# A change to a kernel

A Trainium2 kernel in raw Bass. Each change is traced through the code before it is run; then its result is given, and at the end why.

## The inputs

From the reference program:

~~~python
kernel_name = 'mk_recurrent_d2_jaxref_r8_923da4'
~~~

The reference program's inputs, by name, type and shape:

~~~text
L0_attn_x: float32 [16, 256, 128]
L0_attn_conv_w: float32 [128, 1, 4]
L0_attn_conv_b: float32 [128]
L0_attn_W_r: float32 [128, 128]
L0_attn_b_r: float32 [128]
L0_attn_W_i: float32 [128, 128]
L0_attn_b_i: float32 [128]
L0_attn_log_a: float32 [128]
L0_attn_W_out: float32 [128, 128]
L0_attn_gamma: float32 [128]
L0_ffn_ln1_g: float32 [128]
L0_ffn_ln1_b: float32 [128]
L0_ffn_w_qkv: float32 [128, 384]
L0_ffn_b_qkv: float32 [384]
L0_ffn_w_o: float32 [128, 128]
L0_ffn_b_o: float32 [128]
L0_ffn_ln2_g: float32 [128]
L0_ffn_ln2_b: float32 [128]
L0_ffn_gate_w: float32 [128, 8]
L0_ffn_gate_b: float32 [8]
L0_ffn_W1: float32 [8, 128, 512]
L0_ffn_b1: float32 [8, 512]
L0_ffn_W2: float32 [8, 512, 128]
L0_ffn_b2: float32 [8, 128]
L1_attn_qkv_w: float32 [384, 128]
L1_attn_q_norm_w: float32 [8]
L1_attn_q_norm_b: float32 [8]
L1_attn_k_norm_w: float32 [8]
L1_attn_k_norm_b: float32 [8]
L1_attn_proj_w: float32 [128, 128]
L1_attn_proj_b: float32 [128]
L1_ffn_w_gate: float32 [352, 128]
L1_ffn_w_up: float32 [352, 128]
L1_ffn_w_down: float32 [128, 352]
~~~

## The kernel

This version passes the check below. Parts that the changes do not touch are left out, as marked.

~~~python
from contextlib import ExitStack
import numpy as np
import concourse.bass as bass
from concourse import mybir
F32 = mybir.dt.float32
BF16 = mybir.dt.bfloat16
I32 = mybir.dt.int32
ALU = mybir.AluOpType
ACT = mybir.ActivationFunctionType
AX = mybir.AxisListType
P = 128
D = 128
# ... lines 13 to 15 left out
TILE = 128
NT = 4
GROUP = NT * TILE
SEQS = GROUP // L
E = 8
DFF = 512
FC = DFF // P
I2 = 352
BLK = 16
NB_X = D // BLK
NB_H = I2 // BLK
# ... lines 27 to 49 left out
MORE = {n: sum(w for _, w in MORE_COLS[:i]) for i, (n, _) in enumerate(MORE_COLS)}
# ... lines 51 to 53 left out
VEC = {n: i for i, n in enumerate(VECS)}
NVEC = len(VECS)
MATS = ["W_r", "W_i", "W_out", "wq", "wk", "wv", "wo", "q1", "k1", "v1", "proj"]
MAT = {n: i for i, n in enumerate(MATS)}
ROWS_BC = ["b_o", "gamma", "proj_b"]
ROWI = {n: i for i, n in enumerate(ROWS_BC)}
class Steps:
    def __init__(self, eng, sem, start=0):
        self.eng, self.sem, self.base, self.n = eng, sem, start, 0
    def turn(self, base):
        self.base, self.n = base, 0
    def mark(self, ins):
        self.n += 1
        ins.then_inc(self.sem, 1)
    def sync(self):
        self.eng.wait_ge(self.sem, self.base + self.n)
    def link(self, ins):
        self.mark(ins)
        self.sync()
def tiles(g, n=NT):
    return bass.ds(g * NT, n)
def bc_last(t, n, w):
    return t[:, 0:n].unsqueeze(2).broadcast_to([P, n, w])
class Shared:
# ... lines 78 to 83 left out
    def sem(self, name):
        return self.nc.alloc_semaphore(self.name(name))
    def sb(self, ctx, name, shape, dt=F32):
        return ctx.enter_context(self.nc.sbuf_tensor(self.name(name), shape, dt))
    def ps(self, ctx, name, shape, dt=F32):
        return ctx.enter_context(self.nc.psum_tensor(self.name(name), shape, dt))
# ... lines 90 to 96 left out
def build(nc, x, vecs, b1v, mats, w1, w2, b2, gate_w, rows, gate_b, w4, consts, more, out):
    with ExitStack() as top:
        S = Shared(nc)
        T = x.shape[0]
        S.NG, S.NSEQ, S.NTILE, S.out = T // GROUP, T // L, T // TILE, out
        S.q_scr = [nc.dram_tensor(f"q_scratch{l}", [SLOTS, DK, H, T], BF16).ap() for l in range(2)]
        S.k_scr = [nc.dram_tensor(f"k_scratch{l}", [SLOTS, DK, H, T], BF16).ap() for l in range(2)]
        S.hn_scr = nc.dram_tensor("hn_scratch", [T, D], F32).ap()
        S.w1_dram = w1
        S.y_scr = nc.dram_tensor("y_scratch", [2 * T, D], F32).ap()
        S.x_all = S.sb(top, "x_all", [P, S.NTILE, D])
        S.y_all = S.sb(top, "y_all", [P, S.NTILE, D])
        S.s_all = S.sb(top, "s_all", [P, S.NTILE, D])
        S.v_all = S.sb(top, "v_all", [P, S.NTILE, H, VW])
        S.ks = [S.sb(top, f"ks{u}", [P, H // 2, L], BF16) for u in range(2)]
        S.qs = [S.sb(top, f"qs{u}", [P, H // 2, L], BF16) for u in range(2)]
        S.vec = S.sb(top, "vec", [P, NVEC])
        S.mat = S.sb(top, "mat", [P, len(MATS), D])
        S.row = S.sb(top, "row", [P, len(ROWS_BC), D])
        S.gb_row = S.sb(top, "gb_row", [P, E])
        cst = S.sb(top, "cst", [P, 2, P])
        S.ident, S.center = (cst[:, i, :] for i in range(2))
        S.ident_b = S.sb(top, "ident_b", [P, P], BF16)
        S.m_half = S.sb(top, "m_half", [P, 8])
        S.eps_c = S.sb(top, "eps_c", [P, 1])
        S.quarter = S.sb(top, "quarter", [P, 1])
        S.one = S.sb(top, "one", [P, 1])
        S.hb_r = S.sb(top, "hb_r", [P, 1])
        S.hb_i = S.sb(top, "hb_i", [P, 1])
        S.c4 = S.sb(top, "c4", [P, 1])
        S.wgu_t = S.sb(top, "wgu_t", [P, 2, I2])
        S.wd_t = S.sb(top, "wd_t", [P, 3, D])
        S.stats_ready = S.sem("stats_ready")
        S.x_in, S.w_in, S.w4_in, S.moe_in = (
            S.sem(n) for n in ("x_in", "w_in", "w4_in", "moe_in"))
# ... lines 132 to 165 left out
def fp4_prepare(dve, st, src, nblk, w, m, amax, rs, meanwhile={}):
    def after(step, ins=None):
        if ins is not None:
            st.mark(ins)
        if step in meanwhile:
            meanwhile[step]()
        st.sync()
    after(0)
    after(1, dve.tensor_scalar(amax[:, 0:nblk], amax[:, 0:nblk], 1.0 / 6.0, 1e-12, ALU.mult, ALU.max))
    after(2, dve.reciprocal(rs[:, 0:nblk], amax[:, 0:nblk]))
    after(3, dve.tensor_scalar(rs[:, 0:nblk], rs[:, 0:nblk], 1.0 - 2.0 ** -24, None, ALU.mult))
    after(4, dve.tensor_tensor(by_block(w), by_block(src), bc_last(rs, nblk, BLK), ALU.mult))
    after(5, dve.tensor_scalar(m.bitcast(I32), w.bitcast(I32), 0x7F800000, 0x00400000, ALU.bitwise_and,
                               ALU.bitwise_or))
    return dve.tensor_scalar(m, m, 1.5, 2.0 ** 22, ALU.max, ALU.mult)
FP4_STEPS = 6
def fp4_round(eng, st, w, m, meanwhile=lambda: None):
    st.mark(eng.tensor_tensor(w, w, m, ALU.add))
# ... lines 184 to 188 left out
def phase_setup(S, x, vecs, b1v, mats, w1, w2, b2, gate_w, rows, gate_b, w4, cst, consts, more):
    nc = S.nc
    NW = 6 * P + I2
    NWB = NW // BLK
    N_LOADS = 11
    with ExitStack() as ctx:
# ... lines 195 to 199 left out
        rsc = S.sb(ctx, "rsc", [P, NWB])
# ... lines 201 to 207 left out
        p_gate = S.ps(ctx, "p_gate", [P, 4, E])
# ... lines 209 to 218 left out
        def _(sp):
            sp.dma_start(w4_sb[:], w4).then_inc(S.w4_in, 16)
            sp.dma_start(cst[:], consts.rearrange("p (i n) -> p i n", n=P)).then_inc(S.w_in, 16)
            sp.dma_start(S.x_all[:], x.rearrange("(t p) c -> p t c", p=P)).then_inc(S.x_in, 16)
# ... lines 223 to 226 left out
        def _(act):
# ... lines 228 to 239 left out
            act.activation(lna[:, 0:1], S.v("log_a"), ACT.Exp, scale=-1.0).then_inc(exp_ready, 1)
            st = Steps(act, steps_act)
            st.mark(act.mul(S.hb_r[:], S.v("b_r"), 0.5))
            st.mark(act.mul(S.hb_i[:], S.v("b_i"), 0.5))
            st.mark(act.copy(S.ident_b[:], S.ident))
            act.wait_ge(base_ready, 1)
            st.link(act.activation(lna[:, 3:4], lna[:, 2:3], ACT.Ln))
            st.mark(act.mul(S.c4[:], lna[:, 3:4], 4.0))
# ... lines 248 to 251 left out
            for i in range(2):
                act.copy(S.wgu_t[:, i, :], tp[i][:, 0:I2]).then_inc(moved, 1)
            for i, (_, n) in enumerate(K_CHUNKS):
# ... lines 255 to 266 left out
        def _(dve):
            st = Steps(dve, steps_dve)
            dve.wait_ge(S.w4_in, 16)
            st.mark(fp4_largest(dve, w4_sb[:], NWB, amax))
            st.link(fp4_prepare(dve, st, w4_sb[:], NWB, w4n[:], w4m[:], amax, rsc))
# ... lines 272 to 278 left out
            dve.tensor_copy(S.before_b[:], S.more[:, MORE["before"]:MORE["before"] + P])
            dve.wait_ge(gate_done, 1)
            dve.tensor_copy(S.gcol[:], p_gate[:, 0, :]).then_inc(gcol_ready, 1)
            dve.tensor_copy(S.wo_g[:, 0:D], S.m("wo")).then_inc(wo_ready, 1)
            dve.tensor_tensor(S.gshift[:], p_gate[:, 1, :], S.gb_row[:], ALU.add).then_inc(shift_ready, 1)
            dve.wait_ge(fold_done, 1)
            dve.tensor_copy(S.wo_g[:, D:ROW], p_gate[:, 2, :]).then_inc(wo_ready, 1)
            dve.tensor_copy(S.xbias_g[:], p_gate[:, 3, :]).then_inc(bias_ready, 1)
# ... lines 287 to 300 left out
        def _(pe):
            pe.wait_ge(S.w_in, 16 * N_LOADS)
            for i, name in enumerate(("q1", "k1")):
# ... lines 304 to 306 left out
            for i in range(2):
                for j, (lo, n) in enumerate(K_CHUNKS):
                    col = (3 * i + j) * P
                    pe.transpose(tp[i][:, lo:lo + n], w4q[0:n, col:col + P], S.ident[0:n, 0:n])
            for j, (lo, n) in enumerate(K_CHUNKS):
# ... lines 312 to 314 left out
            pe.matmul(p_gate[:, 0, :], S.more[:, MORE["centre_d"]:MORE["centre_d"] + P], gw[:], start=True, stop=True)
            pe.matmul(p_gate[:, 1, :], S.v("ln2_b").broadcast_to([P, P]), S.gw_sb[:], start=True, stop=True
# ... lines 317 to 319 left out
            pe.matmul(p_gate[:, 2, :], S.more[:, MORE["wo_t"]:MORE["wo_t"] + P], S.gcol[:], start=True, stop=True)
            pe.matmul(p_gate[:, 3, :], S.v("b_o").broadcast_to([P, P]), S.gcol[:], start=True, stop=True
# ... lines 322 to 324 left out
def norm_stats(dve, st, src, stats, mv, ve, eps, stats_ready):
# ... lines 326 to 328 left out
    dve.sem_inc(stats_ready, 1)
# ... lines 330 to 342 left out
def store_all_parts(sp, S, layer, parts, ready, stored):
    def store(g, u):
        cols = bass.ds(g * GROUP, GROUP)
        for part in range(3):
            sp.wait_ge(ready[part], g + 1)
            n, at = 3 - part, SLOT_OF[part]
            sp.dma_start(S.k_scr[layer][at:at + n, :, :, cols].rearrange("s d h t -> (d h) s t"),
                         parts[u][:, 1, part, :].unsqueeze(1).broadcast_to([P, n, GROUP])).then_inc(stored[u], 16)
            n, at = part + 1, SLOT_OF[2 - part]
            sp.dma_start(S.q_scr[layer][at:at + n, :, :, cols].rearrange("s d h t -> (d h) s t"),
                         parts[u][:, 0, 0:n, :]).then_inc(stored[u], 16)
    with sp.Fori(0, S.NG // 2) as pair:
        for u in range(2):
            store(pair * 2 + u, u)
    for u in range(2):
        sp.wait_ge(stored[u], 16 + 16 * STORES * (S.NG // 2))
def parts_free(eng, stored, g, u):
    eng.wait_ge(stored[u], (g - u) * (16 * STORES // 2) + 16)
def phase_pre0(S):
    nc = S.nc
    NG = S.NG
    with ExitStack() as ctx:
        sb = lambda n, shape, dt=F32: S.sb(ctx, n, shape, dt)
        sem = S.sem
# ... lines 367 to 370 left out
        xn, hn, h1_t = two("xn", [P, NT, D]), sb("hn", [P, NT, D]), two("h1_t", [P, GROUP])
        parts, rest = two("parts", [P, 2, 3, GROUP], BF16), two("rest", [P, 2, GROUP])
# ... lines 373 to 375 left out
        names = ("var_ready", "rstd_x_ready", "rstd_h_ready", "xn_ready", "xn_turned", "xnt_ready", "xn_kept", "hn_ready",
                 "hn_turned", "ht_ready", "gates_in", "gates_kept", "qkv_done", "part1_ready", "rest_ready",
                 "part2_ready", "parts_ready", "v_kept")
        (var_ready, rstd_x_ready, rstd_h_ready, xn_ready, xn_turned, xnt_ready, xn_kept, hn_ready, hn_turned, ht_ready,
         gates_in, gates_kept, qkv_done, part1_ready, rest_ready, part2_ready, parts_ready, v_kept) = (
            sem(n) for n in names)
        stored = [sem("stored0"), sem("stored1")]
# ... lines 383 to 385 left out
        def xn_t(g):
            return S.s_all[:, now(g), :].rearrange("p n c -> p (n c)")
        @block.sync
        def _(sp):
            for u in range(2):
                sp.sem_inc(stored[u], 16)
            store_all_parts(sp, S, 0, parts, (part1_ready, part2_ready, parts_ready), stored)
        @block.gpsimd
        def _(pool):
# ... lines 395 to 419 left out
            for t in range(NG + 1):
                if t + 2 < NG:
                    scales(t + 2)
                if t + 1 < NG:
# ... lines 424 to 427 left out
        def _(dve):
            st = Steps(dve, steps_dve)
            def statistics(g):
                u = g % 2
                for n in range(NT):
                    last = dve.bn_stats(stats[:, n, :], S.x_all[:, g * NT + n, :])
# ... lines 434 to 441 left out
            def normalised(g):
# ... lines 443 to 448 left out
                for n in range(NT):
                    last = dve.tensor_scalar(xn[u][:, n, :], S.x_all[:, g * NT + n, :], mv[u][:, n, 0:1],
                                             rstd_x[u][:, n:n + 1], ALU.subtract, ALU.mult)
                last.then_inc(xn_ready, 1)
            def left_over(g):
# ... lines 454 to 457 left out
                for i, (ps, bias) in enumerate(((p_q[u], "b_q"), (p_k[u], "b_k"))):
# ... lines 459 to 468 left out
            for t in range(NG + 1):
                if t + 1 < NG:
                    normalised(t + 1)
                if t + 2 < NG:
# ... lines 473 to 477 left out
        def _(act):
            def second_norm(g):
# ... lines 480 to 484 left out
                for n in range(NT):
                    last = act.activation(hn[:, n, :], xn[u][:, n, :], ACT.Copy, scale=rstd_h[u][:, n:n + 1])
                last.then_inc(hn_ready, 1)
            def turned(g):
# ... lines 489 to 494 left out
                act.activation(h1_t[u][:], p_hn[:], ACT.Identity, bias=S.v("ln1_b"), scale=S.v("ln1_g")
                               ).then_inc(ht_ready, 1)
            def first_part(g):
                u = g % 2
                act.wait_ge(qkv_done, g + 1)
                parts_free(act, stored, g, u)
# ... lines 501 to 510 left out
            for t in range(NG + 1):
                if t + 1 < NG:
# ... lines 513 to 515 left out
                if t + 1 < NG:
# ... lines 517 to 520 left out
        def _(pe):
            def turn(g):
# ... lines 523 to 530 left out
                if g:
                    pe.wait_ge(ht_ready, g)
                for n in range(NT):
                    last = pe.transpose(p_hn[:, n * P:(n + 1) * P], hn[:, n, :], S.ident)
                last.then_inc(hn_turned, 1)
            def gate_columns(g):
# ... lines 537 to 539 left out
                for n in range(NT):
                    last = pe.matmul(p_g[:, n * E:(n + 1) * E], S.s_all[:, g * NT + n, :], S.gcol[:],
                                     start=True, stop=True)
                last.then_inc(gates_in, 1)
            def qkv(g):
                u = g % 2
                pe.wait_ge(ht_ready, g + 1)
# ... lines 547 to 557 left out
            for t in range(NG):
                if t + 1 < NG:
# ... lines 560 to 562 left out
def phase_attention(S, layer):
# ... lines 564 to 566 left out
    with ExitStack() as ctx:
        sb = lambda n, shape, dt=F32: S.sb(ctx, n, shape, dt)
        sem = S.sem
# ... lines 570 to 593 left out
        if layer == 0:
            stats, mv, ve, rstd = sb("stats", [P, 2, 6]), sb("mv", [P, 2, 2]), sb("ve", [P, 2]), sb("rstd", [P, 2])
            hn = [sb(f"hn{u}", [P, 2, D]) for u in range(2)]
# ... lines 597 to 620 left out
        def base(b, kind):
            return 0 if kind == "first" else BASE0 if kind == "start" else BASE1 + (b - 1) * len(SEQ)
        def bank_of(kind, u, i):
            before = {"first": 0, "start": BASE0, "middle": BASE1 + (1 - u) * len(SEQ), "last": BASE1}[kind]
# ... lines 625 to 639 left out
        USES = {"first": FIRST, "start": SEQ0, "middle": SEQ, "last": LAST}
# ... lines 641 to 643 left out
        def _(sp):
            def load(b, u, half):
                quarter = HALF // 2
                cols = bass.ds(b * L, L)
                for scr, dst in ((S.k_scr[layer], ks[u]), (S.q_scr[layer], qs[u])):
                    for g in range(2):
                        heads = slice(half * HALF + g * quarter, half * HALF + (g + 1) * quarter)
                        sp.dma_start(dst[g * SIDE:g * SIDE + PARTS_K, half * quarter:(half + 1) * quarter, :],
# ... lines 652 to 663 left out
            def keep_rows(c, u):
                if layer == 0:
                    sp.wait_ge(hn_ready, c + 2)
                    sp.dma_start(S.hn_scr.rearrange("(t p) c -> p t c", p=P)[:, bass.ds(2 * c, 2), :], hn[u][:]
                                 ).then_inc(hn_kept[u], 16)
            if layer == 0:
                for u in range(2):
                    sp.sem_inc(hn_kept[u], 16)
# ... lines 672 to 680 left out
            maxima_to_queries(0, 0, 0, left(0, "first", ("rows", 0)))
# ... lines 682 to 699 left out
        def _(pool):
# ... lines 701 to 714 left out
            def rows_ready(c, u, nth):
# ... lines 716 to 725 left out
                for n in range(2):
                    pool.tensor_scalar(hn[u][:, n, :], x_now[:, n, 0:D], mv[:, n, 0:1], rstd[:, n:n + 1],
# ... lines 728 to 733 left out
            split(0, 0, left(0, "first", ("max", HALF - 3)))
            split(0, 1, left(0, "first", ("max", H - 3)))
# ... lines 736 to 749 left out
        def _(dve):
            sn = Steps(dve, steps_norm)
            def consume(c, use, bk, what):
# ... lines 753 to 759 left out
                elif kind == "rows":
                    dve.wait_ge(bank_full, use + 1)
                    if not (isinstance(c, int) and c == 0):
# ... lines 763 to 766 left out
            def norm(c, use, bk, stage):
# ... lines 768 to 777 left out
                else:
# ... lines 779 to 783 left out
                    else:
                        dve.tensor_tensor(S.s_all[:, two, :], proj, S.rowbc("proj_b", 2), ALU.add
                                          ).then_inc(bank_free, 1)
            def statistics(c, x_added):
                dve.wait_ge(bank_free, x_added)
                dve.sem_inc(S.stats_ready, 1)
# ... lines 790 to 792 left out
            def variances(c):
                dve.wait_ge(stats_done, c + 1)
                dve.sem_inc(S.stats_ready, 1)
# ... lines 796 to 800 left out
            def seq(b, u, kind):
                for s, first, uses in steps(kind):
                    for i, what in enumerate(uses, first):
# ... lines 804 to 810 left out
            dve.sem_inc(bank_free, N_BANK)
            if layer == 0:
                dve.sem_inc(hn_ready, 1)
            for i, what in enumerate(FIRST):
                consume(0, i, bank_of("first", 0, i), what)
# ... lines 816 to 823 left out
        def _(act):
# ... lines 825 to 829 left out
            def seq(b, u, kind):
                for s in range(STEPS):
                    act.wait_ge(pr_free, b * STEPS + s + 1)
                    for k in range(2):
                        act.wait_ge(score_full, b * HALVES + 2 * s + k + 1)
                        act.activation(pr[s % N_PR][:, 2 * k:2 * k + 2, :], score[k][:], ACT.Exp, scale=SCALE
# ... lines 836 to 840 left out
            act.sem_inc(exp_done, 2)
            act.sem_inc(o_moved, 2)
# ... lines 843 to 845 left out
        def _(pe):
# ... lines 847 to 853 left out
            def produce(c, u, use, bk, what, stage_before=None):
# ... lines 855 to 860 left out
                elif kind == "rows":
                    pe.wait_ge(parts_ready, c * 2 + i + 1)
                    pe.sem_inc(turn_started, 1)
# ... lines 864 to 867 left out
                elif i < 2:
                    if i == 0:
                        pe.wait_ge(o_moved, 2 * c + 4)
                    for hg in range(HG):
                        last = pe.transpose(bk[:, hg * P:(hg + 1) * P], o_raw[:, hg, i * P:(i + 1) * P], S.ident)
                elif i == 2:
                    pe.sem_inc(o_turned, 1)
# ... lines 875 to 884 left out
            def scores(b, u, s, maxima):
                hg, kt = divmod(s, 2)
# ... lines 887 to 890 left out
                for k in range(2):
# ... lines 892 to 897 left out
                    for j in range(2):
                        h = hg * JT + 2 * k + j
# ... lines 900 to 907 left out
            def values(b, u, s):
                hg, kt = divmod(s, 2)
# ... lines 910 to 914 left out
                for j in range(JT):
                    last = pe.matmul(p_o[32 * j:32 * j + VW, hg, :], vs[u][:, kt, hg * JT + j, :],
                                     pr[s % N_PR][:, j, :], start=kt == 0, stop=kt == 1)
                last.then_inc(pr_free, 1)
            def seq(b, u, kind):
                for s, first, uses in steps(kind):
                    own = [(sequence_of(what, b), u if sequence_of(what, 0) == 0 else 1 - u, base(b, kind) + i,
                            bank_of(kind, u, i), what) for i, what in enumerate(uses, first) if what[0] == "max"]
                    scores(b, u, s, own)
                    for i, what in enumerate(uses, first):
# ... lines 925 to 933 left out
            pe.sem_inc(pr_free, N_PR)
            pe.sem_inc(o_turned, 1)
            pe.wait_ge(o_set, 1)
            for i, what in enumerate(FIRST):
                produce(0, 0, i, bank_of("first", 0, i), what)
# ... lines 939 to 945 left out
def phase_moe(S):
    nc = S.nc
    N = S.NTILE
    with ExitStack() as ctx:
        sb = lambda n, shape, dt=F32: S.sb(ctx, n, shape, dt)
        sem = S.sem
# ... lines 952 to 986 left out
        tr, ti, a2, hs = (sb(n, [P, GROUP]) for n in ("tr", "ti", "a2", "hs"))
# ... lines 988 to 1002 left out
        turned, ht_ready, h_full, hid_act, hid_dve, y_full, y_ready = (
            sem(n) for n in ("turned", "ht_ready", "h_full", "hid_act", "hid_dve", "y_full", "y_ready"))
# ... lines 1005 to 1007 left out
        BEGIN = [START_LAST * g // (S.NG - 1) for g in range(S.NG)]
        def recurrence(s, parts):
            for g, begin in enumerate(BEGIN):
                if s - begin in parts:
                    parts[s - begin](g)
        def x_turned(g):
            return S.s_all[:, g * NT:(g + 1) * NT, :].rearrange("p n c -> p (n c)")
# ... lines 1015 to 1068 left out
        def _(dve):
# ... lines 1070 to 1077 left out
            st.mark(dve.memset(one8[:], 1.0))
            st.link(dve.memset(more_b[:], 1.0))
            st.mark(dve.memset(more_b[:, :, 0:1], 0.0))
# ... lines 1081 to 1125 left out
            st.mark(dve.tensor_scalar(empty[:], pair[:], 0.0, float(4 * P * N), ALU.is_lt, ALU.mult))
            st.link(dve.tensor_scalar(pair_i[:], pair[:], 0.0, None, ALU.max))
            st.mark(dve.tensor_scalar(token_i[:], pair_i[:], 1, None, ALU.logical_shift_right))
            st.link(dve.tensor_tensor(to_i[:], pair[:], empty[:], ALU.add))
            dve.sem_inc(indexed, 1)
# ... lines 1131 to 1151 left out
            def convolve_first(g):
# ... lines 1153 to 1157 left out
                sc.mark(tap(g, 1))
# ... lines 1159 to 1162 left out
            def gate(g):
                dve.wait_ge(tanh_i, g + 1)
                dve.scalar_tensor_tensor(ti[:], ti[:], 1.0, xc[:].rearrange("p s t -> p (s t)"), ALU.add, ALU.mult
                                         ).then_inc(gated, 1)
# ... lines 1167 to 1186 left out
            def keep_s(g):
                dve.wait_ge(rms_ready, g + 1)
                dve.wait_ge(s_raw, g + 1)
                for n in range(g * NT, (g + 1) * NT):
                    dve.scalar_tensor_tensor(S.s_all[:, n, :], S.s_all[:, n, :], rms[:, n % NT:n % NT + 1],
                                             S.row[:, ROWI["gamma"], :], ALU.mult, ALU.mult)
            work = {0: convolve_first, 1: convolve_last, 6: gate, 7: clip, 9: scale_input, 10: scan, 16: mean_squares,
# ... lines 1194 to 1204 left out
        def _(act):
            def turned_in(j):
                act.wait_ge(turned, j + 1)
                act.activation(h2_t[j % 2][:], p_t[:, 0:SLOT], ACT.Identity, bias=S.v("ln2_b"), scale=S.v("ln2_g")
                               ).then_inc(ht_ready, 1)
# ... lines 1210 to 1215 left out
            def tanh_of_r(g):
# ... lines 1217 to 1219 left out
                act.activation(tr[:], p_r[:], ACT.Tanh, bias=S.hb_r[:], scale=0.5).then_inc(tanh_r, 1)
            def tanh_of_i(g):
                act.wait_ge(gates_i, g + 1)
                act.activation(ti[:], p_i[:], ACT.Tanh, bias=S.hb_i[:], scale=0.5).then_inc(tanh_i, 1)
                act.wait_ge(tanh_r, g + 1)
                act.activation(tr[:], tr[:], ACT.Exp, bias=S.c4[:], scale=S.c4[:]).then_inc(decayed, 1)
# ... lines 1226 to 1230 left out
            def input_scale(g):
                act.wait_ge(clipped, g + 1)
                act.activation(a2[:], a2[:], ACT.Sqrt, bias=S.quarter[:], scale=-0.25).then_inc(sc_ready, 1)
# ... lines 1234 to 1248 left out
            for c in range(N // CHUNK):
                act.wait_ge(slots_matched, c + 1)
                for n in range(c * CHUNK, (c + 1) * CHUNK):
                    last = act.activation(by_slot[:, :, n, 1, :], by_slot[:, :, n, 0, :], ACT.Copy, scale=float(n + 1))
                last.then_inc(tiles_coded, 1)
                act.wait_ge(tiles_coded, c + 1)
                for k in range(2):
                    last = act.activation(by_slot[:, k, chunk(c), 0, :], by_slot[:, k, chunk(c), 0, :], ACT.Copy,
                                          scale=S.more[:, MORE["code"] + k:MORE["code"] + k + 1])
# ... lines 1258 to 1268 left out
        def _(pe):
# ... lines 1270 to 1287 left out
            def turn(j):
                pe.wait_ge(blk_in[j % U], 16 * (j // U) + 16)
                if j:
                    pe.wait_ge(ht_ready, j)
                pe.transpose(p_t[:, 0:SLOT], blk[j % U], S.ident).then_inc(turned, 1)
            def hidden(j):
                r = j % 2
                pe.wait_ge(w1_in[j % 3], 16 * (j // 3) + 16)
                pe.wait_ge(ht_ready, j + 1)
# ... lines 1297 to 1326 left out
            def project_s(g):
                pe.wait_ge(hs_ready, g + 1)
                pe.wait_ge(tanh_r, min(g + 2, S.NG))
# ... lines 1330 to 1346 left out
def phase_update(S):
    nc = S.nc
    NG = S.NG
    with ExitStack() as ctx:
        sb = lambda n, shape, dt=F32: S.sb(ctx, n, shape, dt)
        sem = S.sem
        both = [sb(f"both{u}", [P, NT, 2, D]) for u in range(2)]
        acc, th, zg = (sb(n, [P, NT, D]) for n in ("acc", "th", "zg"))
        stats, mv = sb("stats", [P, NT, 6]), sb("mv", [P, NT, 2])
        ve, rstd, shift = sb("ve", [P, NT]), sb("rstd", [P, NT]), sb("shift", [P, NT])
        xn_t = sb("xn_t", [P, GROUP])
        raw, sq, nrm = sb("raw", [P, NT, 2 * D]), sb("sq", [P, NT, 2 * D]), sb("nrm", [P, NT, 2, D])
        head_var, head_std = sb("head_var", [P, NT, 2, H]), sb("head_std", [P, NT, 2, H])
        nrm_t, rest = sb("nrm_t", [P, 2, GROUP]), sb("rest", [P, 2, GROUP])
        k_sum, k_shift = sb("k_sum", [P, SEQS]), sb("k_shift", [P, SEQS])
        parts = [sb(f"parts{u}", [P, 2, 3, GROUP], BF16) for u in range(2)]
        p_x, p_qkv, p_t = S.ps(ctx, "p_x", [P, 512]), S.ps(ctx, "p_qkv", [P, NT, 512]), S.ps(ctx, "p_t", [P, 2, GROUP])
        steps_dve, steps_pool = sem("steps_dve"), sem("steps_pool")
        names = ("acc_ready", "tanh_ready", "gated", "x_ready", "var_ready", "normed", "rstd_ready", "xn_turned", "xt_ready",
                 "qkv_done", "raw_ready", "v_kept", "sq_ready", "head_var_ready", "head_std_ready", "nrm_ready",
                 "nrm_turned", "nrm_t_ready", "shift_ready", "part1_ready", "rest_ready", "part2_ready", "parts_ready")
        (acc_ready, tanh_ready, gated, x_ready, var_ready, normed, rstd_ready, xn_turned, xt_ready, qkv_done, raw_ready,
# ... lines 1369 to 1371 left out
        stored = [sem("stored0"), sem("stored1")]
# ... lines 1373 to 1377 left out
        def turns(turn):
            for t in range(NG + 3):
                turn(*(t - back if 0 <= t - back < NG else None for back in range(4)))
        @block.sync
        def _(sp):
# ... lines 1383 to 1387 left out
            def store(g):
                u, cols = g % 2, slice(g * GROUP, (g + 1) * GROUP)
                for part in range(3):
                    sp.wait_ge(ready[part], g + 1)
                    n, at = 3 - part, SLOT_OF[part]
                    sp.dma_start(S.k_scr[1][at:at + n, :, :, cols].rearrange("s d h t -> (d h) s t"),
                                 parts[u][:, 1, part, :].unsqueeze(1).broadcast_to([P, n, GROUP])).then_inc(stored[u], 16)
                    n, at = part + 1, SLOT_OF[2 - part]
                    sp.dma_start(S.q_scr[1][at:at + n, :, :, cols].rearrange("s d h t -> (d h) s t"),
                                 parts[u][:, 0, 0:n, :]).then_inc(stored[u], 16)
            def turn(a, b, c, d):
                if a is not None and a + 1 < NG:
# ... lines 1400 to 1404 left out
            for u in range(2):
                sp.wait_ge(stored[u], 16 * STORES * (NG // 2))
        @block.gpsimd
        def _(pool):
# ... lines 1409 to 1414 left out
            def add(g):
                pool.wait_ge(gated, g + 1)
                pool.tensor_tensor(S.x_all[:, now(g), :], S.x_all[:, now(g), :], zg[:], ALU.add).then_inc(x_ready, 1)
# ... lines 1418 to 1440 left out
        def _(dve):
            st = Steps(dve, steps_dve)
            def k_centre(g):
# ... lines 1444 to 1447 left out
                dve.sem_inc(shift_ready, 1)
# ... lines 1449 to 1479 left out
            def gate(g):
                dve.wait_ge(tanh_ready, g + 1)
                if g:
                    dve.wait_ge(x_ready, g)
                st.link(dve.scalar_tensor_tensor(zg[:], th[:], 1.0, acc[:], ALU.add, ALU.mult))
                dve.scalar_tensor_tensor(zg[:], zg[:], 0.5, S.s_all[:, now(g), :], ALU.mult, ALU.mult).then_inc(gated, 1)
# ... lines 1486 to 1495 left out
            def statistics(g):
                dve.wait_ge(x_ready, g + 1)
                for n in range(NT):
                    last = dve.bn_stats(stats[:, n, :], S.x_all[:, g * NT + n, :])
# ... lines 1500 to 1506 left out
            def turn(a, b, c, d):
# ... lines 1508 to 1515 left out
                if a is not None:
                    gate(a)
# ... lines 1518 to 1523 left out
        def _(act):
            def first_part(g):
# ... lines 1526 to 1528 left out
                if g >= 2:
                    act.wait_ge(stored[u], 16 * STORES * (g // 2))
# ... lines 1531 to 1535 left out
            def normalise(g):
                act.wait_ge(rstd_ready, g + 1)
                for n in range(NT):
                    t = g * NT + n
                    last = act.activation(S.y_all[:, t, :], S.x_all[:, t, :], ACT.Identity, bias=shift[:, n:n + 1],
                                          scale=rstd[:, n:n + 1])
                last.then_inc(normed, 1)
            def tanh(g):
                act.wait_ge(acc_ready, g + 1)
                if g:
                    act.wait_ge(gated, g)
                act.activation(th[:], acc[:], ACT.Tanh, scale=0.5).then_inc(tanh_ready, 1)
            def head_scale(g):
# ... lines 1549 to 1551 left out
                act.activation(head_std[:], head_var[:], ACT.Sqrt, bias=S.eps_c[:], scale=1.0 / DK).then_inc(head_std_ready, 1)
            def turned(g):
# ... lines 1554 to 1556 left out
                act.copy(xn_t[:], p_x[:]).then_inc(xt_ready, 1)
            def second_part(g):
                u = g % 2
                act.wait_ge(rest_ready, g + 1)
                act.copy(parts[u][:, :, 1, :], rest[:]).then_inc(part2_ready, 1)
            def keep(g):
                act.wait_ge(qkv_done, g + 1)
                if g:
                    act.wait_ge(nrm_ready, 2 * g)
                    act.wait_ge(sq_ready, g)
                act.copy(raw[:], p_qkv[:, :, 0:2 * D]).then_inc(raw_ready, 1)
                act.copy(S.v_all[:, now(g), :, 0:DK], p_qkv[:, :, 2 * D:3 * D].rearrange("p n (h d) -> p n h d", d=DK)
                         ).then_inc(v_kept, 1)
            def head_affine(g):
                act.wait_ge(nrm_turned, 2 * g + 1)
                if g:
                    act.wait_ge(rest_ready, g)
                for s in range(SEQS):
                    cols = slice(s * L, (s + 1) * L)
                    last = act.activation(nrm_t[:, 1, cols], p_t[:, 1, cols], ACT.Identity, bias=S.v("kn_b"),
                                          scale=S.v("kn_w"), accum_out=k_sum[:, s:s + 1])
                last.then_inc(nrm_t_ready, 1)
                act.wait_ge(nrm_turned, 2 * g + 2)
                act.activation(nrm_t[:, 0, :], p_t[:, 0, :], ACT.Identity, bias=S.v("qn_b"), scale=S.v("qn_w")
                               ).then_inc(nrm_t_ready, 1)
            def turn(a, b, c, d):
                if d is not None:
                    first_part(d)
                if b is not None:
                    normalise(b)
                if a is not None:
                    tanh(a)
                if c is not None:
                    head_scale(c)
                if b is not None:
                    turned(b)
                if d is not None:
                    second_part(d)
                if b is not None:
                    keep(b)
                if c is not None:
                    head_affine(c)
            turns(turn)
        @block.tensor
        def _(pe):
            def qkv(g):
                pe.wait_ge(normed, g + 1)
                if g:
                    pe.wait_ge(xt_ready, g)
                for n in range(NT):
                    last = pe.transpose(p_x[:, n * P:(n + 1) * P], S.y_all[:, g * NT + n, :], S.ident)
                last.then_inc(xn_turned, 1)
                pe.wait_ge(xt_ready, g + 1)
                if g:
                    pe.wait_ge(v_kept, g)
                w = S.mat[:, MAT["q1"]:MAT["v1"] + 1, :].rearrange("p i c -> p (i c)")
                for n in range(NT):
                    last = pe.matmul(p_qkv[:, n, 0:3 * D], xn_t[:, n * P:(n + 1) * P], w, start=True, stop=True)
                last.then_inc(qkv_done, 1)
            def turn_heads(g):
                for k, i in enumerate(K_THEN_Q):
                    pe.wait_ge(nrm_ready, 2 * g + k + 1)
                    if g:
                        pe.wait_ge(nrm_t_ready, 2 * g)
                    for n in range(NT):
                        last = pe.transpose(p_t[:, i, n * P:(n + 1) * P], nrm[:, n, i, :], S.ident)
                    last.then_inc(nrm_turned, 1)
            def turn(a, b, c, d):
                if b is not None:
                    qkv(b)
                if c is not None:
                    turn_heads(c)
            turns(turn)
def phase_ffn1(S):
    nc = S.nc
    NG = S.NG
    with ExitStack() as ctx:
        sb = lambda n, shape, dt=F32: S.sb(ctx, n, shape, dt)
        sem = S.sem
        NX, NH = GROUP // BLK, NT * NB_H
        xw, xm, xq = (sb(n, [P, GROUP]) for n in ("xw", "xm", "xq"))
# ... lines 1638 to 1655 stand in the diff
            turn(0, True, False)
            if NG > 2:
                with eng.Fori(0, (NG - 2) // 2) as pair:
                    turn(pair * 2 + 1, False, False)
                    turn(pair * 2 + 2, False, False)
            turn(NG - 1, False, True)
        @block.sync
        def _(sp):
            sp.sem_inc(stored, 16)
            with sp.Fori(0, NG) as g:
                sp.wait_ge(out_ready, g + 1)
                sp.dma_start(out_v[:, tiles(g), :], o[:]).then_inc(stored, 16)
            sp.wait_ge(stored, 16 * NG + 16)
        z3 = z[:].rearrange("p (n c) -> p n c", c=D)
        def pair_cols(t, i):
            return t[:, 2 * i * I2:2 * (i + 1) * I2].rearrange("p (n c) -> p n c", c=I2)
        @block.gpsimd
        def _(pool):
            st = Steps(pool, steps_pool)
            def values(w, nblk, amax, q, done):
                fp4_value(pool, w[:], nblk, amax, q[:]).then_inc(done, 1)
            def round_input(g):
                st.turn(g * 2)
                pool.wait_ge(x_scaled, g + 1)
# ... lines 1680 to 1688 stand in the diff
                if not first:
# ... lines 1690 to 1778 stand in the diff
        @block.tensor
        def _(pe):
            def inputs(g):
                pe.wait_ge(xq_ready, g + 1)
                for n in range(NT):
                    last = pe.transpose(p_t[0][:, n * P:(n + 1) * P], xq[:, n * P:(n + 1) * P], S.ident)
# ... lines 1785 to 1791 stand in the diff
                        last = pe.matmul(dst[:, j, 0:I2], xq_t[:, n * P:(n + 1) * P], S.wgu_t[:, i, :],
                                         start=True, stop=True)
                    last.then_inc(full, 1)
            def down(g):
                pe.wait_ge(hq_ready, g + 1)
                for n in range(NT):
                    for i, (lo, w) in enumerate(K_CHUNKS):
                        turned = pe.transpose(p_t[i][0:w, n * P:(n + 1) * P], hq[:, n * I2 + lo:n * I2 + lo + w],
# ... lines 1800 to 1806 stand in the diff
                                         S.wd_t[0:w, i, :], start=i == 0, stop=i == len(K_CHUNKS) - 1)
                last.then_inc(z_done, 1)
            def turn(g, first, last):
                gate_up(g, 1)
                if not first:
                    down(g - 1)
                if not last:
                    inputs(g + 1)
                    gate_up(g + 1, 0)
            inputs(0)
            gate_up(0, 0)
            turns(pe, turn)
            down(NG - 1)
_OUT = "out_dram"
def layout(inputs):
    a = {n: np.asarray(x) for n, x in inputs.items()}
    L0, F0, L1, F1 = "L0_attn_", "L0_ffn_", "L1_attn_", "L1_ffn_"
    x = np.ascontiguousarray(a[L0 + "x"]).reshape(-1, D)
    cw = a[L0 + "conv_w"].reshape(D, 4)
    order = sorted(range(H), key=lambda h: (h // (H // 2), side(h), place(h)))
    dh = lambda t: t.reshape(t.shape[:-1] + (H, DK))[..., order, :].swapaxes(-1, -2).reshape(t.shape)
    heads = lambda t: np.repeat(t, H)
    vecs = np.stack([cw[:, 0], cw[:, 1], cw[:, 2], cw[:, 3], a[L0 + "conv_b"], a[L0 + "b_r"], a[L0 + "b_i"],
                     a[L0 + "log_a"], a[F0 + "ln1_g"], a[F0 + "ln1_b"], dh(a[F0 + "b_qkv"][0:D]),
                     dh(a[F0 + "b_qkv"][D:2 * D]), a[F0 + "ln2_g"], a[F0 + "ln2_b"], heads(a[L1 + "q_norm_w"]),
                     heads(a[L1 + "q_norm_b"]), heads(a[L1 + "k_norm_w"]), heads(a[L1 + "k_norm_b"]), a[F0 + "b_o"],
                     a[F0 + "b_qkv"][2 * D:]], axis=1)
    wqkv, qkv1 = a[F0 + "w_qkv"], a[L1 + "qkv_w"].T
    mats = np.stack([a[L0 + "W_r"].T, a[L0 + "W_i"].T, a[L0 + "W_out"].T, dh(wqkv[:, 0:D]),
                     dh(wqkv[:, D:2 * D]), wqkv[:, 2 * D:], a[F0 + "w_o"], dh(qkv1[:, 0:D]).T,
                     dh(qkv1[:, D:2 * D]).T, qkv1[:, 2 * D:],
                     a[L1 + "proj_w"].T], axis=1)
    def by_rows(w):
        t = np.zeros((3 * P, D), np.float32)
        t[0:I2] = w
        return t.reshape(3, P, D).transpose(1, 0, 2).reshape(P, 3 * D)
    w4 = np.concatenate([by_rows(a[F1 + "w_gate"]), by_rows(a[F1 + "w_up"]), a[F1 + "w_down"]], axis=1)
    w1 = a[F0 + "W1"].transpose(1, 0, 2)
    w2 = a[F0 + "W2"].reshape(E, FC, P, D).transpose(2, 0, 1, 3)
    b1 = a[F0 + "b1"]
    rows = np.concatenate([a[F0 + "b_o"], a[L0 + "gamma"], a[L1 + "proj_b"]])
    eye = np.eye(P, dtype=np.float32)
    block = np.kron(np.full((DK, DK), 1.0 / DK, np.float32), np.eye(H, dtype=np.float32))
    consts = np.concatenate([eye, eye - block], axis=1)
    f32 = lambda t: np.asarray(t, np.float32)
    every = lambda t: np.broadcast_to(f32(t), (P, len(t)))
    parts = {
        "before": f32(np.triu(np.ones((P, P)), 1) - 1.0),
        "centre_d": eye - f32(1.0 / D),
        "wo_t": a[F0 + "w_o"].T,
        "iota": every(np.arange(P)),
        "slot": every(np.arange(NSLOT)),
        "row0": every(np.arange(NSLOT) * SLOT),
        "order": every(E - np.arange(E)),
        "blocks": every(np.arange(32) * SLOT),
        "expert": f32(np.arange(P) % E)[:, None],
        "pick": f32(np.arange(P)[:, None] // E == np.arange(3)[None, :]),
        "code": f32(2 * np.arange(P)[:, None] + np.arange(2)[None, :]),
    }
    more = np.concatenate([parts[n] for n, _ in MORE_COLS], axis=1)
    got = dict(x=x, vecs=vecs, b1=b1, mats=mats, w1=w1, w2=w2, b2=a[F0 + "b2"],
               gate_w=a[F0 + "gate_w"], rows=rows, gate_b=a[F0 + "gate_b"],
               w4=w4, consts=consts, more=more)
    return {f"{n}_dram": np.ascontiguousarray(t) for n, t in got.items()}
def kernel(**inputs):
    import concourse.bacc as bacc
    from concourse.bass_utils import run_bass_kernel_spmd
    arrays = layout(inputs)
    nc = bacc.Bacc("TRN2", target_bir_lowering=False, num_devices=1)
    aps = [nc.dram_tensor(n, t.shape, mybir.dt.from_np(t.dtype), kind="ExternalInput").ap()
           for n, t in arrays.items()]
    out = nc.dram_tensor(_OUT, arrays["x_dram"].shape, F32, kind="ExternalOutput").ap()
    build(nc, *aps, out)
    r = run_bass_kernel_spmd(nc, [arrays], core_ids=[0])
    return r.results[0][_OUT].reshape(np.asarray(inputs["L0_attn_x"]).shape)
~~~

## The check

Each version is built for the chip and then run in the instruction-level simulator with its race detector on. The run must end, and the outputs must be finite and agree with the reference within bounds. A version can fail by a data race, a semaphore race, a deadlock, NaN or inf, wrong values, a read of memory that it has not written, or a refusal by the build. The simulator fills memory that was never written with NaN and refuses most reads of bytes that still belong to an earlier tile.

## Change 1, to the kernel above

~~~diff
--- before.py
+++ after.py
@@ -1638,18 +1638,17 @@
         amax_x, amax_h, rsc = sb("amax_x", [P, NX]), sb("amax_h", [P, NH]), sb("rsc", [P, NH])
         xq_t = sb("xq_t", [P, GROUP])
         hw = NT * I2
-        th, hg, hv, hm, hn, hq = (sb(n, [P, hw]) for n in ("th", "hg", "hv", "hm", "hn", "hq"))
+        hg, hv, hm, hn, hq = (sb(n, [P, hw]) for n in ("hg", "hv", "hm", "hn", "hq"))
         hq_t = sb("hq_t", [P, 3, GROUP])
-        tz, z, o = sb("tz", [P, GROUP]), sb("z", [P, GROUP]), sb("o", [P, NT, D])
+        z, o = sb("z", [P, GROUP]), sb("o", [P, NT, D])
         p_gate, p_up = (S.ps(ctx, n, [P, 2, 512]) for n in ("p_gate", "p_up"))
         p_t = [S.ps(ctx, f"p_t{i}", [P, 512]) for i in range(3)]
         p_z = S.ps(ctx, "p_z", [P, 512])
         steps_x, steps_h, steps_pool = sem("steps_x"), sem("steps_h"), sem("steps_pool")
-        names = ("x_scaled", "z_scaled", "h_rounded", "xq_ready", "xq_turned", "xt_ready", "gate_full", "up_full", "th_ready",
-                 "gate_free", "up_free", "hq_ready", "hq_turned",
-                 "ht_ready", "z_done", "tz_ready", "out_ready", "stored", "z_kept")
-        (x_scaled, z_scaled, h_rounded, xq_ready, xq_turned, xt_ready, gate_full, up_full, th_ready, gate_free, up_free,
-         hq_ready, hq_turned, ht_ready, z_done, tz_ready, out_ready, stored, z_kept) = (sem(n) for n in names)
+        names = ("x_scaled", "z_scaled", "h_rounded", "xq_ready", "xq_turned", "xt_ready", "gate_full", "up_full",
+                 "gate_ready", "up_free", "hq_ready", "hq_turned", "ht_ready", "z_done", "z_ready", "out_ready", "stored")
+        (x_scaled, z_scaled, h_rounded, xq_ready, xq_turned, xt_ready, gate_full, up_full, gate_ready, up_free,
+         hq_ready, hq_turned, ht_ready, z_done, z_ready, out_ready, stored) = (sem(n) for n in names)
         block = ctx.enter_context(nc.Block())
         out_v = S.out.rearrange("(t p) c -> p t c", p=P)
         def turns(eng, turn):
@@ -1680,9 +1679,11 @@
                 st.link(fp4_round(pool, st, xw[:], xm[:]))
                 values(xw, NX, amax_x, xq, xq_ready)
             def output(g):
-                pool.wait_ge(z_scaled, g + 1)
+                pool.wait_ge(z_ready, g + 2)
                 pool.wait_ge(stored, g * 16 + 16)
-                pool.tensor_tensor(o[:], z3, S.x_all[:, tiles(g), :], ALU.add).then_inc(out_ready, 1)
+                pool.tensor_tensor(o[:], z3, S.s_all[:, tiles(g), :], ALU.mult).then_inc(z_scaled, 1)
+                pool.wait_ge(z_scaled, g + 2)
+                pool.tensor_tensor(o[:], o[:], S.x_all[:, tiles(g), :], ALU.add).then_inc(out_ready, 1)
             def turn(g, first, last):
                 if not last:
                     round_input(g + 1)
@@ -1690,89 +1691,74 @@
                     output(g - 1)
                 pool.wait_ge(h_rounded, g + 1)
                 values(hn, NH, amax_h, hq, hq_ready)
+            pool.sem_inc(z_scaled, 1)
             round_input(0)
             turns(pool, turn)
             output(NG - 1)
         @block.vector
         def _(dve):
             sx, sh = Steps(dve, steps_x), Steps(dve, steps_h)
-            def gate(g, i):
-                dve.wait_ge(th_ready, g * 2 + i + 1)
-                dve.scalar_tensor_tensor(pair_cols(hg, i), pair_cols(th, i), 1.0, p_gate[:, :, 0:I2],
-                                         ALU.add, ALU.mult).then_inc(gate_free, 1)
             def up(g, i):
-                dve.wait_ge(gate_free, g * 2 + i + 2)
+                dve.wait_ge(gate_ready, g * 2 + i + 2)
                 dve.wait_ge(up_full, g * 2 + i + 1)
-                dve.scalar_tensor_tensor(pair_cols(hv, i), pair_cols(hg, i), 0.5, p_up[:, :, 0:I2],
-                                         ALU.mult, ALU.mult).then_inc(up_free, 1)
-            def output_gate(g):
-                dve.wait_ge(tz_ready, g + 1)
-                dve.scalar_tensor_tensor(z[:], tz[:], 1.0, p_z[:], ALU.add, ALU.mult).then_inc(z_kept, 1)
-            def output_scale(g):
-                dve.wait_ge(z_kept, g + 2)
-                dve.scalar_tensor_tensor(z3, z3, 0.5, S.s_all[:, tiles(g), :], ALU.mult, ALU.mult
-                                         ).then_inc(z_scaled, 1)
+                dve.tensor_tensor(pair_cols(hv, i), pair_cols(hg, i), p_up[:, :, 0:I2], ALU.mult).then_inc(up_free, 1)
             def source(g):
                 return S.y_all[:, tiles(g), :].rearrange("p n c -> p (n c)")
             def largest_input(g):
                 sx.turn(g * FP4_STEPS)
+                if not (isinstance(g, int) and g == 0):
+                    dve.wait_ge(xq_ready, g)
                 sx.mark(fp4_largest(dve, source(g), NX, amax_x))
             def round_input(g, meanwhile={}):
                 fp4_prepare(dve, sx, source(g), NX, xw[:], xm[:], amax_x, rsc, meanwhile).then_inc(x_scaled, 1)
             def turn(g, first, last):
                 sh.turn(g * (FP4_STEPS + 2))
-                gate(g, 0)
                 if last:
                     up(g, 0)
                 else:
                     largest_input(g + 1)
                     round_input(g + 1, {0: lambda: up(g, 0)})
-                gate(g, 1)
                 up(g, 1)
                 dve.wait_ge(x_scaled, g + 1 if last else g + 2)
                 if not first:
                     dve.wait_ge(hq_ready, g)
                 dve.wait_ge(up_free, 2 * g + 3)
                 sh.mark(fp4_largest(dve, hv[:], NH, amax_h))
-                sh.mark(fp4_prepare(dve, sh, hv[:], NH, hn[:], hm[:], amax_h, rsc,
-                                    {} if first else {5: lambda: output_gate(g - 1)}))
-                if not first:
-                    output_scale(g - 1)
-                sh.sync()
+                sh.link(fp4_prepare(dve, sh, hv[:], NH, hn[:], hm[:], amax_h, rsc))
                 fp4_round(dve, sh, hn[:], hm[:]).then_inc(h_rounded, 1)
-            dve.sem_inc(z_kept, 1)
-            dve.sem_inc(gate_free, 1)
             dve.sem_inc(up_free, 1)
             largest_input(0)
             round_input(0)
             turns(dve, turn)
-            output_gate(NG - 1)
-            output_scale(NG - 1)
         @block.scalar
         def _(act):
             def inputs(g):
                 act.wait_ge(xq_turned, g + 1)
                 act.copy(xq_t[:], p_t[0][:]).then_inc(xt_ready, 1)
-            def tanh(g, i):
+            def silu(g, i):
                 act.wait_ge(gate_full, g * 2 + i + 1)
-                act.activation(pair_cols(th, i), p_gate[:, :, 0:I2], ACT.Tanh, scale=0.5).then_inc(th_ready, 1)
+                act.wait_ge(up_free, g * 2 + i)
+                act.activation(pair_cols(hg, i), p_gate[:, :, 0:I2], ACT.Silu).then_inc(gate_ready, 1)
             def hidden(g):
                 act.wait_ge(hq_turned, g + 1)
                 for i, (_, n) in enumerate(K_CHUNKS):
                     act.copy(hq_t[0:n, i, :], p_t[i][0:n, :]).then_inc(ht_ready, 1)
             def output(g):
                 act.wait_ge(z_done, g + 1)
-                act.activation(tz[:], p_z[:], ACT.Tanh, scale=0.5).then_inc(tz_ready, 1)
+                act.wait_ge(z_scaled, g + 1)
+                act.activation(z[:], p_z[:], ACT.Silu).then_inc(z_ready, 1)
             def turn(g, first, last):
-                tanh(g, 1)
+                silu(g, 1)
                 if not first:
                     hidden(g - 1)
                     output(g - 1)
                 if not last:
                     inputs(g + 1)
-                    tanh(g + 1, 0)
+                    silu(g + 1, 0)
+            act.sem_inc(z_ready, 1)
+            act.sem_inc(gate_ready, 1)
             inputs(0)
-            tanh(0, 0)
+            silu(0, 0)
             turns(act, turn)
             hidden(NG - 1)
             output(NG - 1)
@@ -1785,7 +1771,7 @@
                 last.then_inc(xq_turned, 1)
                 pe.wait_ge(xt_ready, g + 1)
             def gate_up(g, pair):
-                for i, (free, dst, full) in enumerate(((gate_free, p_gate, gate_full), (up_free, p_up, up_full))):
+                for i, (free, dst, full) in enumerate(((gate_ready, p_gate, gate_full), (up_free, p_up, up_full))):
                     pe.wait_ge(free, g * 2 + pair + 1)
                     for j in range(2):
                         n = 2 * pair + j
@@ -1800,7 +1786,7 @@
                                               S.ident)
                 turned.then_inc(hq_turned, 1)
                 pe.wait_ge(ht_ready, (g + 1) * 3)
-                pe.wait_ge(z_kept, g + 1)
+                pe.wait_ge(z_ready, g + 1)
                 for n in range(NT):
                     for i, (_, w) in enumerate(K_CHUNKS):
                         last = pe.matmul(p_z[:, n * D:(n + 1) * D], hq_t[0:w, i, n * P:(n + 1) * P],
~~~

### Trace

1. The diff, hunk by hunk.
   - Allocations: `th` and `tz` go. `hg`, `z` and `o` stay. Semaphores `th_ready`, `gate_free`, `tz_ready`, `z_kept` go; `gate_ready`, `z_ready` arrive.
   - Pool `output`: waits `z_ready`, multiplies `z3` by `S.s_all` into `o`, increments `z_scaled`, waits on it, then adds `S.x_all`. `pool.sem_inc(z_scaled, 1)` is new.
   - Vector: `gate`, `output_gate`, `output_scale` go. `up` becomes a `tensor_tensor` of `hg` and `p_up`. `largest_input` gains a wait on `xq_ready`. The last prepare step becomes one `sh.link`.
   - Scalar: `silu` reads `p_gate` into `hg`; `output` reads `p_z` into `z`. Two seeds are added.
   - Tensor: `gate_up` frees `p_gate` by `gate_ready`; `down` frees `p_z` by `z_ready`.

2. Names. The list has 8 names up to `up_full`, then 9 from `gate_ready` to `stored`. The tuple has the same 17 in the same order. No line in the changed hunks uses a removed name. SBUF only shrinks. PSUM stays at 2+2+3+1 = 8 banks.

3. `p_gate` reuse. Let k = 2g+i. The seed sets `gate_ready` to 1, and silu k takes it to k+2. `gate_up` waits `g * 2 + pair + 1`: k=0 needs 1 (seed), k=1 needs 2 (silu 0 done), k=2 needs 3 (silu 1 done). Silu is now the only reader of `p_gate`, so each refill follows its read. `gate_full` at k+1 covers the write before the read.

4. `hg`. `up` waits `gate_ready` at k+2, so silu k has landed. The column pair i is rewritten by silu k+2, and its old reader is up k. `act.wait_ge(up_free, g * 2 + i)` for index k+2 asks for k+2; the seed gives 1 and up k takes the count to k+2. Values: silu 0 waits 0, silu 1 waits 1 (seed), silu 2 waits 2 (up 0 done), silu at NG-1, i=1 waits 2·NG-1, which is up index 2·NG-3. Exact.

5. `p_up`. PE waits `up_free` at k+1, so up k-1 is complete. `up` has one PSUM input and one SBUF input in fp32, which is legal on the Vector engine. The Trainium skill's PSUM page limits such an instruction to one PSUM tensor input. ACT on `p_gate` beside DVE on `p_up` uses different banks.

6. What did the removed `gate(g, 0)` protect? It stood ahead of `largest_input(g + 1)` and waited on a chain through `gate_full`, `xt_ready`, `xq_turned` and `xq_ready`.
   - `amax_x`: pool `values(xw, NX, amax_x, xq, xq_ready)` for g reads it, and `largest_input(g+1)` now writes after `dve.wait_ge(xq_ready, g)` with argument g+1. That count means values(g) is done. Closed, and `xw`, `xm` follow, being written later on DVE.
   - `xq`: pool rewrites it in `round_input(g+1)` with no wait on `xq_turned`; is PE still transposing xq(g)? Pool waits `x_scaled` at g+2, incremented by the last prepare instruction. Before it, at step 0, `meanwhile` runs `up(g, 0)`, which waits `gate_ready` at 2g+2. That needs silu(g,0), `gate_full`, and PE matmuls after `inputs(g)` with its `xt_ready` wait. The transposes are therefore complete. Closed by `{0: lambda: up(g, 0)}`.

7. Vector step counts. `sx`: the largest plus five marks inside the prepare = 6 = `FP4_STEPS`. `sh`: largest 1, prepare 5, link 1, `fp4_round` 1 = 8 = `FP4_STEPS + 2`. The former mark, then later sync, is now a link with the same count. `hm` and `hn` are read by `fp4_round` after that sync. `rsc` is shared: the x prepare is finished by the wait on `x_scaled` before the h prepare, and the h prepare by its syncs before the next x prepare.
   `hv`: `up(g,0)` overwrites what the previous h prepare read at step 4, which its step sync completed. `dve.wait_ge(up_free, 2 * g + 3)` covers up(g,1) before the largest reads it.

8. `hq`. Pool rewrites it at turn g while PE `down(g-1)` may be reading it. Pool `output(g-1)` comes first and waits `z_ready` at g+1, meaning ACT output(g-1), which waited `z_done` at g, after those transposes. At g=0 there is no earlier reader. Ordered.

9. `z`, `p_z`, `o`. Seeds: `z_ready` 1, `z_scaled` 1.
   - ACT output(g) waits `z_scaled` at g+1: g=0 by the seed, g=1 needs 2, which is the multiply of 0 done reading `z`.
   - Pool output(g) waits `z_ready` at g+2: ACT output(g) done.
   - PE down(g) waits `z_ready` at g+1: output(g-1) has read `p_z`.
   - `o`: `stored` at 16g+16 means store g-1 is finished; the add waits `z_scaled` at g+2, hence the multiply; the store waits `out_ready`. The Pool read after write has its semaphore, as the Trainium skill's GPSIMD page requires where program order is not enough. All Pool operands are SBUF.

10. Could increments meet a wait ambiguously? `gate_ready` and `z_ready` are raised by ACT only. Silu k+1 needs `gate_full`, whose PE producer waited `gate_ready` at k+2. ACT output(g+1) needs PE down(g+1), which waited `z_ready` at g+2. `z_scaled` increments are separated by Pool's own wait. Up k+1 needs a refill that waited `up_free` at k+2. Each count has one way to be reached.

11. Deadlock, first trip. ACT inputs(0), silu 0; DVE largest_input(1) waits `xq_ready` 1, which pool `round_input(0)` gives. Then up 0 runs; PE gate_up(0,1) gets `gate_ready` 2 and `up_free` 2. ACT silu 1, DVE up 1. ACT inputs(1) needs `round_input(1)`, already enabled; silu 2 needs `up_free` 2.
    Middle turn g: ACT output(g-1) needs `z_scaled` g, from pool output(g-2) in its turn g-1. That needs `z_ready` g, from ACT's turn g-1. PE down(g-1) needs `hq_ready` g, from DVE and Pool turn g-1. DVE's `hq_ready` g is the same event.
    Last: `up(g, 0)` goes straight ahead, then ACT hidden and output(NG-1) use `z_scaled` NG, from pool output(NG-2) ahead of its final values. No cycle.

12. Values. Before, the product was (1+tanh(g/2))·g·0.5·up, which is silu(g)·up. The output likewise was silu(z)·s, and x is added after. No factor 0.5 is left over or lost. Silu is in the Trainium skill's ScalarE list, with back end placing the table loads; its error budget there is not given. Small differences could flip an FP4 rounding, the remaining numerical doubt along with how the simulator evaluates `ACT.Silu`.

13. Weighing: no unordered access, ambiguous count or cycle was found. The riskiest effect is Pool's rewrite of `xq` after `gate(g, 0)` was removed, closed by `up(g, 0)` at step 0 ahead of the `x_scaled` increment; the riskiest new access is ACT writing `hg`, closed by `act.wait_ge(up_free, g * 2 + i)`. The forecast is a pass.

Verdict before the run: it passes the check (chance of passing: 86 in 100).

### Result

The version passed the check. It also gave the right result on a Trainium2 chip.

## Why change 1 passed

A near version failed with a data race:

~~~text
RaceCondition: Single-core race (core 0)
READ(amax_x_420) without proper synchronization with prior op WRITE(amax_x_420) which is DVE instruction #1612, but this READ is only synchronized with DVE instructions through #1611.
Prior Instruction I-12170 : DVE TensorReduce out=[dt.float32@amax_x_420_set:[[32, 128], [1, 32]]] in=[dt.float32@y_all_2_set+512:[[4096, 128], [16, 32], [1, 16]]] op=AluOpType.max axis=AxisListType.X apply_absolute_value=True  update:S[steps_x_438]++1
[cut]
~~~

From that version to this one:

~~~diff
--- before.py
+++ after.py
@@ -1707,4 +1707,6 @@
             def largest_input(g):
                 sx.turn(g * FP4_STEPS)
+                if not (isinstance(g, int) and g == 0):
+                    dve.wait_ge(xq_ready, g)
                 sx.mark(fp4_largest(dve, source(g), NX, amax_x))
             def round_input(g, meanwhile={}):
~~~

The weakest place is `amax_x`. Pool's `values(xw, NX, amax_x, xq, xq_ready)` for group g reads it, and Vector's `largest_input(g + 1)` overwrites it. Before the change, `gate(g, 0)` stood ahead of that write and waited on `th_ready`. That came through `gate_full`, `xt_ready` and `xq_turned` from `xq_ready` g+1, so Pool had finished. The change removes `gate`, and `up(g, 0)` runs only at prepare step 0, after the largest has been issued.

The added `dve.wait_ge(xq_ready, g)`, called with g+1, restores the order directly. The near version lacks exactly this wait. Its message names the write: DVE #1612, a TensorReduce into `amax_x` from `y_all_2_set+512`. Since NT·D = 4·128 = 512, this is `largest_input(1)`, and its `steps_x` update is the `sx.mark`. The read is synchronized only through #1611. The message does not name the reader; it is likely Pool's `values` for group 0.

The deciding rule, from the message and the code, is that an overwrite on one engine must wait for the other engine's last read. `xq` stays ordered because `up(g, 0)` precedes the `x_scaled` increment. The `hg` reuse is closed by `act.wait_ge(up_free, g * 2 + i)`.

The trace in hindsight. The forecast was right. Step 6 decided it: it asked what the removed `gate(g, 0)` had protected, found `amax_x`, and closed it with `dve.wait_ge(xq_ready, g)`. Its claim that `xq_ready` g+1 means `values` is done rests on the left-out body of `fp4_value`, and step 7's reads in `fp4_round` rest partly on left-out lines. The result settles step 12's doubt about FP4 rounding and `ACT.Silu` for these inputs, in the simulator and on the chip. Step 13 ranks `xq` and `hg` as riskiest, while the near version broke at `amax_x`, which step 6 had already closed.

To carry over. When a change deletes an operation together with its semaphore wait, list each buffer that the following instructions on that engine overwrite, and find the wait that now covers the other engines' last reads of it. A wait placed later in the sequence, such as inside `meanwhile`, does not cover an earlier write.
